# A change to a kernel

A Trainium2 kernel in raw Bass. Each change is traced through the code before it is run; then its result is given, and at the end why.

## The inputs

The reference program's inputs, by name, type and shape:

~~~text
L0_attn_hidden_states: float32 [2, 1024, 256]
L0_attn_Wq: float32 [256, 256]
L0_attn_Wk: float32 [256, 256]
L0_attn_Wv: float32 [256, 256]
L0_attn_Wo: float32 [256, 256]
L0_attn_splat_positions: float32 [16, 8, 16]
L0_attn_splat_directions: float32 [16, 8, 16]
L0_attn_splat_log_scales: float32 [16, 8]
L0_attn_splat_log_amplitudes: float32 [16, 8]
L0_attn_directional_strength: float32 []
L0_attn_position_sensitivity: float32 []
L0_attn_gsa_strength: float32 []
L0_ffn_gate_w: float32 [256, 768]
L0_ffn_up_w: float32 [256, 768]
L0_ffn_down_w: float32 [768, 256]
L0_ffn_gate_scale: float32 [768]
L0_ffn_up_scale: float32 [768]
L0_ffn_down_scale: float32 [256]
L1_attn_memory: float32 [256, 128]
L1_attn_Wq: float32 [1024, 256]
L1_attn_Wk: float32 [1024, 128]
L1_attn_Wv: float32 [1024, 128]
L1_attn_Wo: float32 [256, 1024]
L1_attn_log_beta: float32 [8]
L1_attn_g_state: float32 [256]
L1_attn_b_state: float32 [256]
L1_attn_g_mem: float32 [128]
L1_attn_b_mem: float32 [128]
L1_ffn_ln1_w: float32 [256]
L1_ffn_ln2_w: float32 [256]
L1_ffn_kv_d_w: float32 [256, 64]
L1_ffn_q_d_w: float32 [256, 64]
L1_ffn_k_u_w: float32 [64, 128]
L1_ffn_v_u_w: float32 [64, 256]
L1_ffn_q_u_w: float32 [64, 128]
L1_ffn_rope_k_w: float32 [256, 128]
L1_ffn_rope_q_w: float32 [64, 128]
L1_ffn_o_w: float32 [256, 256]
L1_ffn_sh_gate: float32 [256, 128]
L1_ffn_sh_up: float32 [256, 128]
L1_ffn_sh_down: float32 [128, 256]
L1_ffn_r_gate: float32 [7, 256, 128]
L1_ffn_r_up: float32 [7, 256, 128]
L1_ffn_r_down: float32 [7, 128, 256]
L1_ffn_router_w: float32 [256, 7]
L1_ffn_router_b: float32 [7]
~~~

## The kernel

This version passes the check below. Parts that the changes do not touch are left out, as marked.

~~~python
from collections import deque
from contextlib import ExitStack, contextmanager
from itertools import islice
import numpy as np
import concourse.bass as bass
from concourse import mybir
F32 = mybir.dt.float32
F32R = mybir.dt.float32r
BF16 = mybir.dt.bfloat16
U32 = mybir.dt.uint32
ALU = mybir.AluOpType
ACT = mybir.ActivationFunctionType
X_AXIS = mybir.AxisListType.X
P = 128
B, S, D = 2, 1024, 256
T = B * S
NT = T // P
DC = D // P
NB = T // 512
H, HD, NS = 16, 16, 8
QT = S // P
F0 = 768
FC = F0 // P
HH, NM = 8, 256
MC = NM // P
# ... lines 26 to 33 left out
class Kernel:
    def __init__(self, nc, ctx, ins, out):
        self.nc, self.ctx, self.ins, self.out = nc, ctx, ins, out
# ... lines 37 to 39 left out
        self.taken, self.free = [], []
        self.stage_end = self.sem("stage_end")
    def sem(self, name):
        self.n += 1
        if self.free:
            return self.free.pop()
        self.taken.append(self.ctx.enter_context(self.nc.semaphore(f"{name}_{self.n}")))
# ... lines 47 to 54 stand in the diff
    def sb(self, name, shape, dt=F32):
        self.n += 1
        return self.scopes[-1].enter_context(self.nc.sbuf_tensor(f"{name}_{self.n}", shape, dt))
    def sb_right(self, scope, name, shape, dt):
        self.n += 1
        return scope.enter_context(self.nc.sbuf_tensor(f"{name}_{self.n}", shape, dt, side="right"))
    def ps(self, name, shape, dt=F32):
        self.n += 1
        n = int(np.prod(shape[1:]))
        t = self.scopes[-1].enter_context(self.nc.psum_tensor(f"{name}_{self.n}", [P, -(-n // 512) * 512], dt))
        dims = "abcd"[:len(shape) - 1]
        return t[:, 0:n].rearrange(f"p ({' '.join(dims)}) -> p {' '.join(dims)}",
                                   **dict(zip(dims, shape[1:]))) if len(dims) > 1 else t[:, 0:n]
    @contextmanager
    def scope(self):
        with ExitStack() as s:
            self.scopes.append(s)
            yield s
            self.scopes.pop()
# ... lines 74 to 78 left out
    def dve(self, e):
        pass
    def pool(self, e):
        pass
    def sp(self, e):
        pass
class Steps:
    def __init__(self, sem):
        self.sem, self.n = sem, 0
    def __call__(self, instruction):
        instruction.then_inc(self.sem, 1)
        self.n += 1
        return self.n
def products(e, out, pairs):
    last = None
    for n, (lhsT, rhs) in enumerate(pairs):
        last = e.matmul(out, lhsT, rhs, start=n == 0, stop=n == len(pairs) - 1)
    return last
def three(wh, wl, xh, xl, chunks=DC):
# ... lines 98 to 101 left out
        k.ident = k.sb("ident", [P, P])
# ... lines 103 to 107 left out
    def pool(self, e):
        k, step = self.k, Steps(self.made)
        for t in (k.ident, k.identb, k.mask_q, k.mask_2q):
            step(e.memset(t[:], 0.0))
        step(e.memset(k.eps[:], EPS))
        e.wait_ge(self.made, step.n)
        for t in (k.ident, k.identb):
            step(e.affine_select(out=t[:], in_=t[:], compare_op=ALU.not_equal, fill=1.0, base=0, pattern=[[-1, P]],
                                 channel_multiplier=1))
        for t in (k.mask_q[:], k.mask_2q[:, :, P:2 * P]):
            step(e.affine_select(out=t, in_=t, compare_op=ALU.is_ge, fill=BIG, base=0, pattern=[[0, t.shape[1]], [-1, P]],
                                 channel_multiplier=1))
        e.wait_ge(self.made, step.n)
class Moments:
    def __init__(self, k, n=NT, d=D):
# ... lines 123 to 132 stand in the diff
        step(e.tensor_tensor(var[:], st[:, :, 2], st[:, :, 5], ALU.add))
        e.wait_ge(step.sem, step.n)
        step(e.tensor_scalar(mean[:], mean[:], 0.5, None, ALU.mult))
        step(e.tensor_tensor(half[:], half[:], half[:], ALU.mult))
# ... lines 137 to 146 stand in the diff
    def __init__(self, k, rest, rounding):
        self.k, self.rest, self.rounding = k, rest, rounding
        self.vals, self.xh, self.xl = k.vals, k.xh, k.xl
        with k.scope():
            self.wv, self.wvh, self.wvl = k.sb("wv", [P, DC, D]), k.sb("wvh", [P, DC, D], F32R), k.sb("wvl", [P, DC, D], F32R)
            self.m = Moments(k)
            self.xn = [k.sb("xn", [P, D]) for _ in range(2)]
# ... lines 154 to 161 stand in the diff
        e.dma_start(k.x[:, NT // 2:], k.ins["x_b"]).then_inc(self.x_loaded, 16)
        e.dma_start(self.wv[:], k.ins["wv0"]).then_inc(self.wv_loaded, 16)
        for n, (tile, name) in enumerate(zip(self.rounding.raw, ("gate_w", "up_w", "down_w"))):
            e.dma_start(tile[:], k.ins[name]).then_inc(self.rounding.loaded, 16)
            if n == 0:
                for weight, source in self.rest.weights():
                    e.dma_start(weight[:], k.ins[source]).then_inc(self.rest.loaded, 16)
        w = self.rounding
        for tile, name in ((w.gs, "gate_s"), (w.us, "up_s"), (w.dsc, "down_s")):
            e.dma_start(tile[:], k.ins[name]).then_inc(w.scales_loaded, 16)
    def pe(self, e):
        k = self.k
        e.wait_ge(self.wvl_made, 1)
        for t in range(NT + 1):
            p = t % 2
            if t < NT:
# ... lines 178 to 180 left out
                for c in range(DC):
                    turn = e.transpose(self.pt[p][:, c, :], self.xn[p][:, c * P:(c + 1) * P], k.ident[:])
                turn.then_inc(self.turned, 1)
            if t:
                ts = slice((t - 1) * P, t * P)
                if t >= 3:
                    e.wait_ge(self.v_out, t - 2)
                e.wait_ge(self.xl_made, t)
                products(e, self.pv[1 - p][:], [
                    (a[:, c, ts], w[:, c, :]) for c in range(DC)
                    for a, w in ((self.xh, self.wvh), (self.xh, self.wvl), (self.xl, self.wvh))
                ]).then_inc(self.v_in, 1)
# ... lines 193 to 199 stand in the diff
            if t < NT:
                e.wait_ge(self.turned, t + 1)
                e.activation(self.xh[:, :, t * P:(t + 1) * P], self.pt[t % 2][:], ACT.Copy).then_inc(self.xh_made, 1)
            if t:
                e.wait_ge(self.v_in, t)
                e.activation(self.vals[:, t - 1:t, :, 0:HD],
                             self.pv[1 - t % 2][:].rearrange("p (o h d) -> p o h d", o=1, h=H),
                             ACT.Copy).then_inc(self.v_out, 1)
# ... lines 208 to 214 stand in the diff
        step(e.reciprocal(self.m.var[:], self.m.var[:]))
        e.wait_ge(self.steps, step.n)
        for t in range(NT + 1):
            if t < NT:
                if t >= 2:
                    e.wait_ge(self.turned, t - 1)
                e.tensor_scalar(self.xn[t % 2][:], k.x[:, t, :], self.m.mean[:, t:t + 1], self.m.var[:, t:t + 1],
                                ALU.subtract, ALU.mult).then_inc(self.xn_made, 1)
            if t:
                ts = slice((t - 1) * P, t * P)
                e.wait_ge(self.xh_made, t)
                e.tensor_tensor(self.xl[:, :, ts], self.pt[1 - t % 2][:], f32(self.xh[:, :, ts]),
                                ALU.subtract).then_inc(self.xl_made, 1)
                self.rounding.some(e, 1)
    def pool(self, e):
        e.memset(self.vals[:], 0.0).then_inc(self.vals_clear, 1)
        e.wait_ge(self.vals_clear, 1)
        e.memset(self.vals[:, :, :, HD:HD + 1], 1.0).then_inc(self.vals_clear, 1)
class QueriesAndKeys(Stage):
# ... lines 234 to 236 left out
        self.xh, self.xl = k.xh, k.xl
        self.w, self.wh, self.wl = (k.sb(n, [P, DC, 2 * D], t) for n, t in (("w", F32), ("wh", F32R), ("wl", F32R)))
        self.pos, self.dirs, self.half = (k.sb(n, [P, DC, P]) for n in ("pos", "dirs", "half"))
# ... lines 240 to 256 left out
    def weights(self):
        return ((self.w, "wqk0"), (self.pos, "splat_pos"), (self.dirs, "splat_dir"), (self.half, "neg_half"),
                (self.ph, "pos_rows"), (self.dh, "dir_rows"), (self.sc, "splat_scalars"))
    def sp(self, e):
        k = self.k
        for n in range(self.ROUNDS):
            i, s = n // 2, n % 2
            scratch, cols = (k.rec_q, k.rec_k)[s], slice((i % 2) * 512, (i % 2) * 512 + 512)
# ... lines 265 to 340 left out
        b, step = self.b, Steps(self.b_steps)
# ... lines 342 to 351 left out
    def dve(self, e):
        q, step = self.cols, Steps(self.steps)
# ... lines 354 to 357 left out
        def split(n):
            i, s, scale = n // 2, n % 2, (HD ** -0.5, 1.0)[n % 2]
# ... lines 360 to 413 left out
class SwiGLUWeights:
# ... lines 415 to 418 left out
        self.loaded, self.scales_loaded, self.steps = k.sems("loaded scales_loaded steps")
        self.left = None
    def scratch(self, k):
        self.raw = [k.sb("raw", [P, DC * F0]) for _ in range(3)]
        self.unit = k.sb("unit", [P, DC * F0])
# ... lines 424 to 426 left out
        for _ in islice(self.left, count):
            pass
    def operations(self, e):
        unit, step = self.unit, Steps(self.steps)
# ... lines 431 to 456 left out
class SwiGLU(Stage):
# ... lines 458 to 460 left out
        self.xh, self.xl = k.xh, k.xl
# ... lines 462 to 464 left out
            self.py = [k.ps("py", [P, D]) for _ in range(2)]
# ... lines 466 to 469 left out
        self.gate_in, self.up_in, self.silu_made, self.fused, self.fh_made, self.fl_made, self.down_in, self.scaled, self.added = k.sems(
            "gate_in up_in silu_made fused fh_made fl_made down_in scaled added")
# ... lines 472 to 497 left out
    def free(self, m):
# ... lines 499 to 542 left out
    def pool(self, e):
        k = self.k
        for n in range(NT):
            e.wait_ge(self.scaled, n + 1)
            e.tensor_tensor(k.x[:, n, :], k.x[:, n, :], self.y[n % 2][:], ALU.add).then_inc(self.added, 1)
class Together(Stage):
    def __init__(self, *parts):
        self.parts = parts
    def pe(self, e):
        for part in self.parts:
            part.pe(e)
    def act(self, e):
        for part in self.parts:
            part.act(e)
    def dve(self, e):
        for part in self.parts:
            part.dve(e)
    def pool(self, e):
        for part in self.parts:
            part.pool(e)
    def sp(self, e):
        for part in self.parts:
            part.sp(e)
class AttentionOperands:
    def __init__(self, k, kinds, scope):
        self.kinds, self.nk = kinds, len(kinds)
        self.heads = 4 // self.nk
# ... lines 570 to 576 left out
        self.loaded = [k.sem("loaded") for _ in range(3)]
# ... lines 578 to 580 left out
        self.ks.append([k.sb("keys", [P, S], F32R) for _ in range(2)])
# ... lines 582 to 585 left out
    def load(self, k, e, g):
        p = g % 3
        for w, (_, tile, at, rows) in enumerate(self.of):
            u, q, keys = self.head(g, w), self.qs[p][:, w, :], self.ks[p][tile]
# ... lines 590 to 597 left out
class AttentionStart(Stage):
    def __init__(self, k, t):
        self.k, self.t = k, t
        self.ones_made, self.cleared = k.sems("ones_made cleared")
    def pool(self, e):
        for p in range(2):
            for tile in self.t.ks[p]:
                e.memset(f32(tile[:]), 1.0).then_inc(self.ones_made, 1)
    def dve(self, e):
        for p in range(2):
            for w in self.t.zeros:
                e.memset(f32(self.t.qs[p][:, w, :]), 0.0).then_inc(self.cleared, 1)
    def sp(self, e):
        e.wait_ge(self.cleared, 2 * len(self.t.zeros))
        e.wait_ge(self.ones_made, 4)
        for g in range(2):
            self.t.load(self.k, e, g)
class AttentionTiles:
    def __init__(self, k, operands):
        operands.third(k)
        self.negmax = [k.sb("negmax", [P, 2, 4, QT]) for _ in range(2)]
        self.rows = [k.sb("rows", [4 * QT, P], F32R) for _ in range(2)]
        self.probs = [k.sb("probs", [P, 4, 512]) for _ in range(4)]
        self.weighed = [k.sb("weighed", [P, 512]) for _ in range(2)]
        self.rec = [k.sb("rec", [P, 4, 4]) for _ in range(2)]
        self.tmp = [k.sb("tmp", [P, 4, 4, HD]) for _ in range(2)]
        self.px = [k.ps("px", [P, 2, 512]) for _ in range(2)]
        self.pss = [k.ps("pss", [P, 512]) for _ in range(3)]
        self.po = k.ps("po", [P, 512])
class Attention(Stage):
# ... lines 628 to 630 left out
        self.vals, self.heads = k.vals, k.heads
# ... lines 632 to 635 left out
        self.loaded = operands.loaded
# ... lines 637 to 645 left out
    def schedule(self):
# ... lines 647 to 650 left out
        for g in range(groups):
# ... lines 652 to 656 left out
            for what in self.ORDER if g else self.ORDER.replace("v", "", 2):
# ... lines 658 to 667 left out
                elif what in "dt":
                    of, half = halves[what].pop(0)
# ... lines 670 to 676 left out
    def width(self, i):
        half, j = self.blocks[i]
# ... lines 679 to 690 left out
        for what, g, _, _ in self.units:
# ... lines 692 to 707 left out
    def pe(self, e):
        k, tl, ops = self.k, self.t, self.ops
        places, scores, maxed = 0, 0, -1
        for what, g, w, arg in self.units:
# ... lines 712 to 715 left out
            if what == "max":
# ... lines 717 to 724 left out
                for first in range(0, number, self.in_bank(width)):
# ... lines 726 to 730 left out
                    for n in bank:
                        keys = ops.ks[p][ops.of[w + n][1]]
# ... lines 733 to 743 left out
            elif what == "scores":
                keys = ops.ks[p][ops.of[w][1]]
                half, j = self.blocks[arg]
# ... lines 747 to 755 left out
            elif what == "values":
                half, j = self.blocks[arg]
# ... lines 758 to 857 left out
class OutputProjection(Stage):
    def __init__(self, k, weight, into):
        self.k, self.weight, self.into = k, weight, into
        self.heads = k.heads
        with k.scope():
            self.w = k.sb("wo", [P, DC, D])
            self.o = [k.sb("o", [P, D]) for _ in range(4)]
            self.ot = [k.sb("ot", [P, DC, P]) for _ in range(4)]
            self.pt, self.py = [k.ps("pt", [P, DC, P]) for _ in range(4)], [k.ps("py", [P, D]) for _ in range(4)]
        self.loaded, self.o_made, self.turned, self.ot_made, self.y_in, self.added = k.sems(
            "loaded o_made turned ot_made y_in added")
# ... lines 869 to 871 left out
    def pe(self, e):
        k = self.k
        e.wait_ge(self.loaded, 16)
        for t in range(NT):
# ... lines 876 to 879 left out
            for c in range(DC):
                turn = e.transpose(self.pt[p][:, c, :], self.o[p][:, c * P:(c + 1) * P], k.ident[:])
# ... lines 882 to 886 left out
    def act(self, e):
        for t in range(NT):
            p = t % 4
            e.wait_ge(self.turned, t + 1)
            if t >= 4:
                e.wait_ge(self.y_in, t - 3)
            e.activation(self.ot[p][:], self.pt[p][:], ACT.Copy).then_inc(self.ot_made, 1)
    def dve(self, e):
        for t in range(NT):
            e.wait_ge(self.y_in, t + 1)
            e.tensor_tensor(self.into[:, t, :], self.into[:, t, :], self.py[t % 4][:], ALU.add).then_inc(self.added, 1)
    def pool(self, e):
        for t in range(NT):
            if t >= 4:
# ... lines 901 to 950 stand in the diff
                e.wait_ge(self.a_out, 2 * h)
                e.wait_ge(self.c_out, h)
            for n, (lhsT, rhs) in enumerate(((self.wq[:, h], self.kt[b][:]), (self.vt[b], self.kt[b][:]),
                                             (self.vt[b], self.wo[:, h]))):
                for m in range(2):
                    x = e.matmul(self.pa[n][:, m, :], lhsT[:, m * P:(m + 1) * P], rhs, start=True, stop=True)
# ... lines 957 to 1022 stand in the diff
    PAIRS = 8
    def __init__(self, k):
# ... lines 1025 to 1027 left out
        with k.scope():
# ... lines 1029 to 1036 left out
            self.st = [[k.sb("st", [P, self.PAIRS, 6]) for _ in range(2)] for _ in chains]
# ... lines 1038 to 1041 left out
            self.pt = [k.ps("pt", [P, 4, P]) for _ in range(2)]
# ... lines 1043 to 1048 left out
        self.neg_made, self.asked, self.root_made = ([k.sem(n) for _ in chains] for n in "neg_made asked root_made".split())
# ... lines 1050 to 1062 left out
        return self.sw[g % 5][:, i, h, c * P:(c + 1) * P]
    def sp(self, e):
        e.dma_start(self.gs[:], self.k.ins["g_state"]).then_inc(self.loaded, 16)
# ... lines 1066 to 1071 stand in the diff
            e.wait_ge(self.cut_made, n + 1)
            if n >= 2:
                e.wait_ge(self.wt_made, n - 1)
            for h in range(2):
                for c in range(2):
                    x = e.transpose(self.pt[n % 2][:, 2 * h + c, :], self.view(g, q)[:, h, c * P:(c + 1) * P], k.ident[:])
            x.then_inc(self.turned, 1)
# ... lines 1079 to 1116 left out
        for beat in self.beats():
# ... lines 1118 to 1126 left out
            for i in range(2):
                if self.ends(beat - 4):
                    result(beat - 4, i)
                if 0 <= beat - 3 < self.n:
# ... lines 1131 to 1136 stand in the diff
            e.wait_ge(self.neg_made[c], 4 * (g // 4) + r + 1)
            if n >= 7:
                e.wait_ge(self.ra_read, n - 6)
# ... lines 1140 to 1143 left out
        def root(g, r):
            c = g % 4
            e.wait_ge(self.asked[c], 3 * (g // 4) + r + 1)
            e.activation(self.root[c][:], self.z[c][0][:] if r == 0 else self.y[c][:], ACT.Sqrt).then_inc(self.root_made[c], 1)
# ... lines 1148 to 1165 left out
        for beat in self.beats():
            rounds = {r: g for g, r in self.rounds(beat)}
            last = {r: g for g, r in self.rounds(beat - 1)}
# ... lines 1169 to 1191 left out
            for q in range(self.PAIRS + 2):
# ... lines 1193 to 1196 left out
                if q == 4:
                    if w is not None:
                        scores(w, 1, 1)
# ... lines 1200 to 1205 stand in the diff
            e.memset(self.share[:, n:n + 1], -1.0 / (n + 1)).then_inc(self.consts, 1)
            e.memset(self.spread[:, n:n + 1], (n + 1) ** -0.5).then_inc(self.consts, 1)
        e.wait_ge(self.consts, 17)
# ... lines 1209 to 1242 left out
    def start(self, e, g, step):
        c = g % 4
        top, sums = self.top[c], self.sums
        e.wait_ge(self.top_made, 16 * (g + 1))
        step(e.tensor_tensor_scan(sums[:].rearrange("p h n -> p (h n)"), self.carry[:],
                                  top[:].rearrange("p h n -> p (h n)"), 0.0, ALU.mult, ALU.add))
        yield
        e.wait_ge(self.math, step.n)
        step(e.tensor_tensor(sums[:], sums[:], self.share[:].unsqueeze(1).to_broadcast([P, 16, 8]), ALU.mult))
        yield
        e.wait_ge(self.math, step.n)
        step(e.tensor_tensor(sums[:], sums[:], self.spread[:].unsqueeze(1).to_broadcast([P, 16, 8]), ALU.add))
        yield
        e.wait_ge(self.math, step.n)
        e.tensor_reduce(self.neg[c][:], sums[:], X_AXIS, ALU.min).then_inc(self.neg_made[c], 1)
    def newton(self, e, g, r, step, read_a, read_p):
        c = g % 4
        st = self.st[c][r % 2][:].rearrange("p q (h s) -> p (q h) s", h=2)
        old = self.st[c][1 - r % 2][:].rearrange("p q (h s) -> p (q h) s", h=2)
        m, m_old, z, z_old = st[:, :, 1], old[:, :, 1], self.z[c][r % 2][:], self.z[c][1 - r % 2][:]
        neg, m2, root, rec, move, inv2, w, y = (t[c][:] for t in (
# ... lines 1264 to 1333 left out
        if r < 2:
# ... lines 1335 to 1338 left out
            step(e.tensor_tensor(inv2, move, move, ALU.mult))
            at = step.n
            yield
# ... lines 1342 to 1347 stand in the diff
        e.wait_ge(self.loaded, 32)
        e.wait_ge(self.consts, 18)
        def finish(ops):
            for _ in ops:
                pass
        def moments(g, r, between):
            st = self.st[g % 4][r % 2]
# ... lines 1355 to 1419 left out
class NormalisedTranspose:
    def __init__(self, k, src, scale_col, features):
        self.k, self.src, self.scale_col, self.features = k, src, scale_col, features
        self.xh, self.xl = k.xh, k.xl
        with k.scope():
            self.xn = [k.sb("xn", [P, D]) for _ in range(4)]
            self.pt = [k.ps("pt", [P, DC, P]) for _ in range(4)]
        self.xn_made, self.turned, self.th_made, self.tl_made = k.sems("xn_made turned th_made tl_made")
# ... lines 1428 to 1435 left out
    def act(self, e):
        for t in range(NT):
            e.wait_ge(self.turned, t + 1)
            for c in range(DC):
                e.activation(self.xh[:, c, t * P:(t + 1) * P], self.pt[t % 4][:, c, :], ACT.Copy,
                             scale=self.features[:, c:c + 1]).then_inc(self.th_made, 1)
    def dve(self, e):
        k = self.k
        for i in range(NT // 4):
            for t in range(4 * i, 4 * i + 4):
                if t >= 4:
                    e.wait_ge(self.turned, t - 3)
                e.tensor_scalar(self.xn[t % 4][:], self.src[:, t, :], self.scale_col[:, t:t + 1], None,
                                ALU.mult).then_inc(self.xn_made, 1)
            for t in range(4 * i, 4 * i + 4):
                e.wait_ge(self.th_made, DC * (t + 1))
                for c in range(DC):
                    e.scalar_tensor_tensor(self.xl[:, c, t * P:(t + 1) * P], self.pt[t % 4][:, c, :],
                                           self.features[:, c:c + 1], f32(self.xh[:, c, t * P:(t + 1) * P]),
                                           ALU.mult, ALU.subtract).then_inc(self.tl_made, 1)
class LatentProjections(Stage):
    def __init__(self, k):
        self.k = k
        self.vals, self.xh, self.xl = k.vals, k.xh, k.xl
# ... lines 1460 to 1472 left out
            self.pa, self.pb = [k.ps("pa", [P, 512]) for _ in range(2)], [k.ps("pb", [P, 512]) for _ in range(2)]
            self.pv = [k.ps("pv", [P, D]) for _ in range(2)]
# ... lines 1475 to 1481 left out
        for n, src, _ in self.names:
# ... lines 1483 to 1530 left out
        for n, _, _ in self.names:
# ... lines 1532 to 1544 left out
    def dve(self, e):
        k = self.k
        e.wait_ge(self.loaded, 160)
        for m, (n, _, _) in enumerate(self.names):
# ... lines 1549 to 1554 left out
        for i in range(NB):
# ... lines 1556 to 1561 left out
            for n in range(4):
                b, m, scale = n % 2, 4 * i + n, HD ** -0.5 if n < 2 else 1.0
# ... lines 1564 to 1578 left out
class Experts(Stage):
    def __init__(self, k):
        self.k = k
        self.xh, self.xl = k.xh, k.xl
        with k.scope():
# ... lines 1584 to 1595 left out
            with k.scope():
                self.pl = [k.ps("pl", [P, 64]) for _ in range(2)]
                self.xs = [k.sb("xs", [P, DC, P]) for _ in range(2)]
            self.pg, self.pu = [k.ps("pg", [P, 512]) for _ in range(2)], [k.ps("pu", [P, 512]) for _ in range(2)]
            self.py = [k.ps("py", [P, D]) for _ in range(4)]
            self.sg = [k.sb("sg", [P, 512]) for _ in range(2)]
# ... lines 1602 to 1610 stand in the diff
            e.dma_start(tile[:], self.k.ins[name]).then_inc(self.loaded, 16)
        e.wait_ge(self.loaded, 96)
    def pe(self, e):
        k = self.k
        e.wait_ge(self.loaded, 96)
        self.norm.pe(e)
# ... lines 1617 to 1632 left out
        for m in range(NB * NE):
            i, n, b = m // NE, m % NE, m % 2
            x, w = slice(i * 512, i * 512 + 512), slice(n * P, (n + 1) * P)
            if m >= 2:
                e.wait_ge(self.silu_made, m - 1)
            products(e, self.pg[b][:], three(lambda c: self.gh[:, c, w], lambda c: self.gl[:, c, w],
                                             lambda c: self.xh[:, c, x], lambda c: self.xl[:, c, x])).then_inc(self.gate_in, 1)
            if m >= 2:
                e.wait_ge(self.fused, m - 1)
            products(e, self.pu[b][:], three(lambda c: self.uh[:, c, w], lambda c: self.ul[:, c, w],
                                             lambda c: self.xh[:, c, x], lambda c: self.xl[:, c, x])).then_inc(self.up_in, 1)
            if n:
                down(m - 1)
# ... lines 1646 to 1652 stand in the diff
        e.activation(self.uh[:], self.u[:], ACT.Copy).then_inc(self.uh_made, 1)
        self.norm.act(e)
        logits = self.probs[:, :, 0:NR]
        e.wait_ge(self.logits_out, NT)
        e.activation(logits, logits, ACT.Exp, scale=-1.0).then_inc(self.sig_made, 1)
        for m in range(NB * NE):
            b = m % 2
            e.wait_ge(self.gate_in, m + 1)
            if m >= 2:
                e.wait_ge(self.fused, m - 1)
            e.activation(self.sg[b][:], self.pg[b][:], ACT.Silu).then_inc(self.silu_made, 1)
    def route(self, e, step):
# ... lines 1665 to 1689 left out
        step(e.tensor_tensor(wts[:], wts[:], picked[:], ALU.add))
        e.wait_ge(self.steps, step.n)
        step(e.tensor_scalar(wts[:], wts[:], 0.125, None, ALU.mult))
        step(e.memset(total[:], 0.125))
# ... lines 1694 to 1703 stand in the diff
        e.tensor_tensor(self.gl[:], self.g[:], f32(self.gh[:]), ALU.subtract).then_inc(self.weights_lo, 1)
        e.wait_ge(self.uh_made, 1)
        e.tensor_tensor(self.ul[:], self.u[:], f32(self.uh[:]), ALU.subtract).then_inc(self.weights_lo, 1)
        e.wait_ge(self.steps, step.n)
        e.wait_ge(self.weights_lo, 2)
        self.norm.dve(e)
# ... lines 1710 to 1751 left out
class Reuse(Stage):
    def __init__(self, k, again):
        self.again = again
    def pool(self, e):
        for sem in self.again:
            e.sem_clear(sem)
class Store(Stage):
    def __init__(self, k):
        self.k, self.stored = k, k.sem("stored")
    def sp(self, e):
        e.dma_start(self.k.out, self.k.x[:]).then_inc(self.stored, 16)
        e.wait_ge(self.stored, 16)
def stages(k):
    first = k.used()
# ... lines 1766 to 1797 stand in the diff
        with k.scope():
            operands = AttentionOperands(k, ["std"], layer)
            out += [AttentionStart(k, operands), Attention(k, operands, AttentionTiles(k, operands))]
        out.append(OutputProjection(k, "lat_o", k.h))
    with k.scope():
        k.xh, k.xl = k.sb("xh", [P, DC, T], F32R), k.sb("xl", [P, DC, T], F32R)
# ... lines 1804 to 1840 left out
def layout(a):
# ... lines 1842 to 1878 left out
    def heads(w, plain):
# ... lines 1880 to 1907 left out
def kernel(**inputs):
# ... lines 1909 to 1912 left out
    ins = {n: nc.dram_tensor("in_" + n, a.shape, mybir.dt.from_np(a.dtype), kind="ExternalInput").ap()
# ... lines 1914 to 1918 left out
~~~

## The check

Each version is built for the chip and then run in the instruction-level simulator with its race detector on. The run must end, and the outputs must be finite and agree with the reference within bounds. A version can fail by a data race, a semaphore race, a deadlock, NaN or inf, wrong values, a read of memory that it has not written, or a refusal by the build. The simulator fills memory that was never written with NaN and refuses most reads of bytes that still belong to an earlier tile.

## Change 1, to the kernel above

~~~diff
--- before.py
+++ after.py
@@ -47,8 +47,8 @@
         return self.taken[-1]
     def used(self):
         return len(self.taken)
-    def give_back(self, first):
-        self.free = self.taken[first:]
+    def give_back(self, first, through):
+        self.free = self.taken[first:through]
         return list(self.free)
     def sems(self, names):
         return [self.sem(n) for n in names.split()]
@@ -123,10 +123,11 @@
         self.n, self.d = n, d
         self.st = k.sb("bn", [P, n, 6])
         self.mean, self.var, self.half = k.sb("mean", [P, n]), k.sb("var", [P, n]), k.sb("half", [P, n])
-    def dve(self, e, x, step):
+    def start(self, e, x, step, tiles):
+        for t in tiles:
+            step(e.bn_stats(self.st[:, t, :], x[:, t, :]))
+    def finish(self, e, step, done):
         st, mean, var, half = self.st, self.mean, self.var, self.half
-        for t in range(self.n):
-            step(e.bn_stats(st[:, t, :], x[:, t, :]))
         e.wait_ge(step.sem, step.n)
         step(e.tensor_tensor(mean[:], st[:, :, 1], st[:, :, 4], ALU.add))
         step(e.tensor_tensor(half[:], st[:, :, 1], st[:, :, 4], ALU.subtract))
@@ -137,10 +138,8 @@
         e.wait_ge(step.sem, step.n)
         step(e.tensor_scalar(half[:], half[:], 0.25, None, ALU.mult))
         e.wait_ge(step.sem, step.n)
-        step(e.scalar_tensor_tensor(var[:], var[:], 1.0 / self.d, half[:], ALU.mult, ALU.add))
-        e.wait_ge(step.sem, step.n)
-    def steps(self):
-        return self.n + 7
+        e.scalar_tensor_tensor(var[:], var[:], 1.0 / self.d, half[:], ALU.mult, ALU.add).then_inc(done, 1)
+        e.wait_ge(done, 1)
 def half_root(k, e, var):
     return e.activation(var[:], var[:], ACT.Sqrt, bias=k.eps[:])
 class FirstNorm(Stage):
@@ -154,8 +153,9 @@
             self.pt = [k.ps("pt", [P, DC, P]) for _ in range(2)]
             self.pv = [k.ps("pv", [P, D]) for _ in range(2)]
         (self.x_loaded, self.wv_loaded, self.wvh_made, self.wvl_made, self.steps, self.root_made, self.vals_clear,
-         self.xn_made, self.turned, self.xh_made, self.xl_made, self.v_in, self.v_out) = k.sems(
-            "x_loaded wv_loaded wvh_made wvl_made steps root_made vals_clear xn_made turned xh_made xl_made v_in v_out")
+         self.xn_made, self.turned, self.xh_made, self.xl_made, self.v_in, self.v_out, self.var_made) = k.sems(
+            "x_loaded wv_loaded wvh_made wvl_made steps root_made vals_clear xn_made turned xh_made xl_made v_in v_out "
+            "var_made")
     def sp(self, e):
         k = self.k
         e.dma_start(k.x[:, 0:NT // 2], k.ins["x_a"]).then_inc(self.x_loaded, 16)
@@ -193,7 +193,7 @@
     def act(self, e):
         e.wait_ge(self.wv_loaded, 16)
         e.activation(self.wvh[:], self.wv[:], ACT.Copy).then_inc(self.wvh_made, 1)
-        e.wait_ge(self.steps, NT + 7)
+        e.wait_ge(self.var_made, 1)
         half_root(self.k, e, self.m.var).then_inc(self.root_made, 1)
         e.wait_ge(self.vals_clear, 2)
         for t in range(NT + 1):
@@ -208,7 +208,8 @@
     def dve(self, e):
         k, step = self.k, Steps(self.steps)
         e.wait_ge(self.x_loaded, 32)
-        self.m.dve(e, k.x, step)
+        self.m.start(e, k.x, step, range(NT))
+        self.m.finish(e, step, self.var_made)
         e.wait_ge(self.wvh_made, 1)
         e.tensor_tensor(self.wvl[:], self.wv[:], f32(self.wvh[:]), ALU.subtract).then_inc(self.wvl_made, 1)
         e.wait_ge(self.root_made, 1)
@@ -901,50 +902,71 @@
                 e.wait_ge(self.turned, t - 3)
             e.tensor_copy(self.o[t % 4][:].rearrange("p (h d) -> p h d", h=H),
                           self.heads[:, t // QT * H:(t // QT + 1) * H, t % QT, :]).then_inc(self.o_made, 1)
-class HopfieldWeights(Stage):
+class OutputAndMemory(Stage):
     def __init__(self, k):
         self.k = k
+        self.heads = k.heads
         with k.scope():
+            self.w = k.sb("w", [P, DC, D])
+            self.o = [k.sb("o", [P, D]) for _ in range(4)]
+            self.ot = [k.sb("ot", [P, DC, P]) for _ in range(4)]
             self.mem = k.sb("mem", [P, MC, P])
             self.wq, self.wo = (k.sb(n, [P, HH, D]) for n in ("wq", "wo"))
             self.wk, self.wv = (k.sb(n, [P, HH, P]) for n in ("wk", "wv"))
             self.gm, self.bm, self.beta = k.sb("gm", [P, 1]), k.sb("bm", [P, 1]), k.sb("beta", [P, HH])
-            with k.scope():
-                self.mx, self.mh = Moments(k), Moments(k)
-            self.mm = Moments(k, MC, P)
+            self.mx, self.mh, self.mm = Moments(k), Moments(k), Moments(k, MC, P)
             self.mn, self.mt = k.sb("mn", [P, MC, P]), k.sb("mt", [P, NM])
-            self.pt = k.ps("pt", [P, NM])
             self.kt, self.vt = [k.sb("kt", [P, NM]) for _ in range(2)], [k.sb("vt", [P, NM]) for _ in range(2)]
+            self.py = [k.ps("py", [P, 2, D]) for _ in range(3)]
             self.pk, self.pv = k.ps("pk", [P, NM]), k.ps("pv", [P, NM])
             self.pa = [k.ps("pa", [P, 2, D]) for _ in range(3)]
-        (self.loaded, self.steps, self.roots, self.beta_made, self.beta_halved, self.mem_turned, self.mt_made, self.k_in,
-         self.v_in, self.kt_made, self.vt_made, self.folded, self.a_out, self.c_out) = k.sems(
-            "loaded steps roots beta_made beta_halved mem_turned mt_made k_in v_in kt_made vt_made folded a_out c_out")
-        norm = NT + 7
-        self.x_moments = norm
-        self.h_squares = norm + 1 + NT + norm + 4
-        self.mem_moments = self.h_squares + 2 + MC + 7
-        self.mem_normed = self.mem_moments + 1 + MC
+        (self.w_loaded, self.loaded, self.o_made, self.turned, self.ot_made, self.y_in, self.added, self.mem_steps,
+         self.mem_var, self.mem_root, self.beta_made, self.beta_halved, self.mem_normed, self.mem_turned, self.mt_made,
+         self.k_in, self.kt_made, self.vt_made, self.folded, self.a_out, self.c_out, self.x_steps, self.x_var,
+         self.x_root, self.h_made, self.h_steps, self.h_squares, self.h_roots) = k.sems(
+            "w_loaded loaded o_made turned ot_made y_in added mem_steps mem_var mem_root beta_made beta_halved mem_normed "
+            "mem_turned mt_made k_in kt_made vt_made folded a_out c_out x_steps x_var x_root h_made h_steps h_squares "
+            "h_roots")
     def sp(self, e):
-        for tile, name in ((self.mem, "memory"), (self.wq, "hop_q"), (self.wk, "hop_k"), (self.wv, "hop_v"),
-                           (self.wo, "hop_o"), (self.gm, "g_mem"), (self.bm, "b_mem"), (self.beta, "log_beta")):
+        e.dma_start(self.w[:], self.k.ins["wo0"]).then_inc(self.w_loaded, 16)
+        for tile, name in ((self.mem, "memory"), (self.gm, "g_mem"), (self.bm, "b_mem"), (self.beta, "log_beta"),
+                           (self.wk, "hop_k"), (self.wv, "hop_v"), (self.wq, "hop_q"), (self.wo, "hop_o")):
             e.dma_start(tile[:], self.k.ins[name]).then_inc(self.loaded, 16)
         e.wait_ge(self.loaded, 128)
     def pe(self, e):
         k = self.k
-        e.wait_ge(self.loaded, 128)
-        e.wait_ge(self.steps, self.mem_normed)
-        for m in range(MC):
-            turn = e.transpose(self.pt[:, m * P:(m + 1) * P], self.mn[:, m, :], k.ident[:])
-        turn.then_inc(self.mem_turned, 1)
-        e.wait_ge(self.mt_made, 1)
-        for h in range(HH):
-            b = h % 2
+        def turn(t):
+            e.wait_ge(self.o_made, t + 1)
+            if t >= 3:
+                e.wait_ge(self.added, t - 2)
+            for c in range(DC):
+                x = e.transpose(self.py[t % 3][:, 0, c * P:(c + 1) * P], self.o[t % 4][:, c * P:(c + 1) * P], k.ident[:])
+            x.then_inc(self.turned, 1)
+        def keys(h):
             if h:
                 e.wait_ge(self.kt_made, h)
                 e.wait_ge(self.vt_made, h)
-            e.matmul(self.pk[:], self.wk[:, h, :], self.mt[:], start=True, stop=True).then_inc(self.k_in, 1)
-            e.matmul(self.pv[:], self.wv[:, h, :], self.mt[:], start=True, stop=True).then_inc(self.v_in, 1)
+            e.matmul(self.pk[:], self.wk[:, h, :], self.mt[:], start=True, stop=True)
+            e.matmul(self.pv[:], self.wv[:, h, :], self.mt[:], start=True, stop=True).then_inc(self.k_in, 1)
+        e.wait_ge(self.w_loaded, 16)
+        turn(0)
+        for t in range(NT):
+            if t + 1 < NT:
+                turn(t + 1)
+            e.wait_ge(self.ot_made, t + 1)
+            products(e, self.py[t % 3][:, 1], [(self.ot[t % 4][:, c, :], self.w[:, c, :])
+                                               for c in range(DC)]).then_inc(self.y_in, 1)
+        e.wait_ge(self.mem_normed, MC)
+        for m in range(MC):
+            x = e.transpose(self.pa[0][:, 0, m * P:(m + 1) * P], self.mn[:, m, :], k.ident[:])
+        x.then_inc(self.mem_turned, 1)
+        e.wait_ge(self.loaded, 128)
+        e.wait_ge(self.mt_made, 1)
+        keys(0)
+        for h in range(HH):
+            b = h % 2
+            if h + 1 < HH:
+                keys(h + 1)
             e.wait_ge(self.kt_made, h + 1)
             e.wait_ge(self.vt_made, h + 1)
             if h:
@@ -957,66 +979,99 @@
             x.then_inc(self.folded, 1)
     def act(self, e):
         k = self.k
-        e.wait_ge(self.loaded, 128)
-        e.wait_ge(self.steps, self.x_moments)
-        half_root(k, e, self.mx.var).then_inc(self.roots, 1)
-        e.wait_ge(self.steps, self.h_squares)
-        half_root(k, e, k.hop_scale).then_inc(self.roots, 1)
-        half_root(k, e, k.rms).then_inc(self.roots, 1)
-        e.activation(self.beta[:], self.beta[:], ACT.Exp).then_inc(self.beta_made, 1)
-        e.wait_ge(self.steps, self.mem_moments)
-        half_root(k, e, self.mm.var).then_inc(self.roots, 1)
+        for t in range(NT):
+            if t == 12:
+                e.wait_ge(self.mem_var, 1)
+                half_root(k, e, self.mm.var).then_inc(self.mem_root, 1)
+                e.wait_ge(self.loaded, 128)
+                e.activation(self.beta[:], self.beta[:], ACT.Exp).then_inc(self.beta_made, 1)
+            e.wait_ge(self.turned, t + 1)
+            if t >= 4:
+                e.wait_ge(self.y_in, t - 3)
+            e.activation(self.ot[t % 4][:], self.py[t % 3][:, 0].rearrange("p (c q) -> p c q", c=DC),
+                         ACT.Copy).then_inc(self.ot_made, 1)
         e.wait_ge(self.beta_halved, 1)
-        for h in range(HH):
-            b = h % 2
+        def keys(h):
             e.wait_ge(self.k_in, h + 1)
             if h >= 2:
                 e.wait_ge(self.folded, h - 1)
-            e.activation(self.kt[b][:], self.pk[:], ACT.Copy, scale=self.beta[:, h:h + 1]).then_inc(self.kt_made, 1)
+            e.activation(self.kt[h % 2][:], self.pk[:], ACT.Copy, scale=self.beta[:, h:h + 1]).then_inc(self.kt_made, 1)
+        keys(0)
+        keys(1)
+        e.wait_ge(self.x_var, 1)
+        half_root(k, e, self.mx.var).then_inc(self.x_root, 1)
+        for h in range(HH):
             e.wait_ge(self.folded, h + 1)
             e.activation(k.to_scores[:, h], self.pa[0][:], ACT.Copy).then_inc(self.a_out, 1)
             e.activation(k.again[:, h], self.pa[1][:], ACT.Copy).then_inc(self.a_out, 1)
+            if h + 2 < HH:
+                keys(h + 2)
+        e.wait_ge(self.h_squares, 2)
+        half_root(k, e, k.hop_scale).then_inc(self.h_roots, 1)
+        half_root(k, e, k.rms).then_inc(self.h_roots, 1)
     def dve(self, e):
-        k, step = self.k, Steps(self.steps)
-        self.mx.dve(e, k.x, step)
-        e.wait_ge(self.roots, 1)
-        step(e.reciprocal(self.mx.var[:], self.mx.var[:]))
-        e.wait_ge(self.steps, step.n)
+        k = self.k
+        mem, of_x, of_h = Steps(self.mem_steps), Steps(self.x_steps), Steps(self.h_steps)
         for t in range(NT):
-            step(e.tensor_scalar(k.h[:, t, :], k.x[:, t, :], self.mx.mean[:, t:t + 1], self.mx.var[:, t:t + 1],
-                                 ALU.subtract, ALU.mult))
-        e.wait_ge(self.steps, step.n)
-        self.mh.dve(e, k.h, step)
-        mean, var = self.mh.mean, self.mh.var
-        step(e.tensor_copy(k.hop_mean[:], mean[:]))
-        step(e.tensor_copy(k.hop_scale[:], var[:]))
-        e.wait_ge(self.steps, step.n)
-        step(e.tensor_tensor(mean[:], mean[:], mean[:], ALU.mult))
-        e.wait_ge(self.steps, step.n)
-        step(e.tensor_tensor(k.rms[:], mean[:], var[:], ALU.add))
-        for n, root in enumerate((k.hop_scale, k.rms)):
-            e.wait_ge(self.roots, n + 2)
-            step(e.reciprocal(root[:], root[:]))
-        e.wait_ge(self.beta_made, 1)
-        e.tensor_scalar(self.beta[:], self.beta[:], 0.5, None, ALU.mult).then_inc(self.beta_halved, 1)
-        e.wait_ge(self.loaded, 128)
-        self.mm.dve(e, self.mem, step)
-        e.wait_ge(self.roots, 4)
-        step(e.reciprocal(self.mm.var[:], self.mm.var[:]))
-        e.wait_ge(self.steps, step.n)
-        for m in range(MC):
-            step(e.tensor_scalar(self.mn[:, m, :], self.mem[:, m, :], self.mm.mean[:, m:m + 1], self.mm.var[:, m:m + 1],
-                                 ALU.subtract, ALU.mult))
+            if t == 8:
+                e.wait_ge(self.loaded, 128)
+                self.mm.start(e, self.mem, mem, range(MC))
+                self.mm.finish(e, mem, self.mem_var)
+            if t == 14:
+                e.wait_ge(self.mem_root, 1)
+                mem(e.reciprocal(self.mm.var[:], self.mm.var[:]))
+                e.wait_ge(self.beta_made, 1)
+                e.tensor_scalar(self.beta[:], self.beta[:], 0.5, None, ALU.mult).then_inc(self.beta_halved, 1)
+                e.wait_ge(self.mem_steps, mem.n)
+                for m in range(MC):
+                    e.tensor_scalar(self.mn[:, m, :], self.mem[:, m, :], self.mm.mean[:, m:m + 1], self.mm.var[:, m:m + 1],
+                                    ALU.subtract, ALU.mult).then_inc(self.mem_normed, 1)
+            e.wait_ge(self.y_in, t + 1)
+            e.tensor_tensor(k.x[:, t, :], k.x[:, t, :], self.py[t % 3][:, 1], ALU.add).then_inc(self.added, 1)
+            if t:
+                e.wait_ge(self.added, t)
+                self.mx.start(e, k.x, of_x, [t - 1])
         e.wait_ge(self.mem_turned, 1)
-        e.tensor_scalar(self.mt[:], self.pt[:], self.gm[:], self.bm[:], ALU.mult, ALU.add).then_inc(self.mt_made, 1)
-        for h in range(HH):
-            b = h % 2
-            e.wait_ge(self.v_in, h + 1)
+        e.tensor_scalar(self.mt[:], self.pa[0][:, 0], self.gm[:], self.bm[:], ALU.mult, ALU.add).then_inc(self.mt_made, 1)
+        e.wait_ge(self.added, NT)
+        self.mx.start(e, k.x, of_x, [NT - 1])
+        def keys(h):
+            e.wait_ge(self.k_in, h + 1)
             if h >= 2:
                 e.wait_ge(self.folded, h - 1)
-            e.tensor_copy(self.vt[b][:], self.pv[:]).then_inc(self.vt_made, 1)
+            e.tensor_copy(self.vt[h % 2][:], self.pv[:]).then_inc(self.vt_made, 1)
+        keys(0)
+        self.mx.finish(e, of_x, self.x_var)
+        keys(1)
+        e.wait_ge(self.x_root, 1)
+        of_x(e.reciprocal(self.mx.var[:], self.mx.var[:]))
+        e.wait_ge(self.x_steps, of_x.n)
+        for h in range(HH):
+            for t in (2 * h, 2 * h + 1):
+                e.tensor_scalar(k.h[:, t, :], k.x[:, t, :], self.mx.mean[:, t:t + 1], self.mx.var[:, t:t + 1],
+                                ALU.subtract, ALU.mult).then_inc(self.h_made, 1)
             e.wait_ge(self.folded, h + 1)
             e.tensor_copy(k.to_out[:, h], self.pa[2][:]).then_inc(self.c_out, 1)
+            if h + 2 < HH:
+                keys(h + 2)
+            e.wait_ge(self.h_made, 2 * h + 2)
+            self.mh.start(e, k.h, of_h, [2 * h, 2 * h + 1])
+        self.mh.finish(e, of_h, self.h_squares)
+        mean, var = self.mh.mean, self.mh.var
+        of_h(e.tensor_copy(k.hop_mean[:], mean[:]))
+        of_h(e.tensor_tensor(mean[:], mean[:], mean[:], ALU.mult))
+        of_h(e.tensor_copy(k.hop_scale[:], var[:]))
+        e.wait_ge(self.h_steps, of_h.n)
+        e.tensor_tensor(k.rms[:], mean[:], var[:], ALU.add).then_inc(self.h_squares, 1)
+        for n, root in enumerate((k.hop_scale, k.rms)):
+            e.wait_ge(self.h_roots, n + 1)
+            of_h(e.reciprocal(root[:], root[:]))
+    def pool(self, e):
+        for t in range(NT):
+            if t >= 4:
+                e.wait_ge(self.turned, t - 3)
+            e.tensor_copy(self.o[t % 4][:].rearrange("p (h d) -> p h d", h=H),
+                          self.heads[:, t // QT * H:(t // QT + 1) * H, t % QT, :]).then_inc(self.o_made, 1)
 class Hopfield(Stage):
     CHAINS, GROUPS, STEPS, ROUNDS = 4, 2, 3, 3
     BY_ACT = 4
@@ -1066,6 +1121,7 @@
         e.dma_start(self.bs[:], self.k.ins["b_state"]).then_inc(self.loaded, 16)
         e.wait_ge(self.loaded, 32)
     def pe(self, e):
+        e.drain()
         k = self.k
         def turn(g, q):
             n = 8 * g + q
@@ -1131,6 +1187,7 @@
                     for q in range(4 * i, 4 * i + 4):
                         turn(beat - 3, q)
     def act(self, e):
+        e.drain()
         ra = 0
         def relus(g, r, q, n):
             c = g % 4
@@ -1200,6 +1257,7 @@
                     if 1 in rounds:
                         root(rounds[1], 1)
     def pool(self, e):
+        e.drain()
         k = self.k
         e.memset(self.carry[:], 1.0).then_inc(self.consts, 1)
         for n in range(8):
@@ -1342,6 +1400,7 @@
             e.wait_ge(self.math, at)
             step(e.reciprocal(inv2, inv2))
     def dve(self, e):
+        e.drain()
         k = self.k
         step = Steps(self.math)
         self.bn_a, self.bn_p = 0, 0
@@ -1602,9 +1661,9 @@
             self.hz = [k.sb("hz", [P, 512]) for _ in range(2)]
         (self.loaded, self.steps, self.root_made, self.gh_made, self.uh_made, self.weights_lo, self.xs_made,
          self.logits_in, self.logits_out, self.sig_made, self.gate_in, self.up_in, self.silu_made, self.fused,
-         self.h_added, self.y_in, self.y_read) = k.sems(
+         self.h_added, self.y_in, self.y_read, self.var_made, self.squares_made) = k.sems(
             "loaded steps root_made gh_made uh_made weights_lo xs_made logits_in logits_out sig_made gate_in up_in "
-            "silu_made fused h_added y_in y_read")
+            "silu_made fused h_added y_in y_read var_made squares_made")
     def sp(self, e):
         for tile, name in ((self.g, "moe_gate"), (self.u, "moe_up"), (self.dw, "moe_down"), (self.rw, "router_w"),
                            (self.rb, "router_b"), (self.ln2, "ln2_w")):
@@ -1646,7 +1705,7 @@
             if n == NE - 1:
                 down(m)
     def act(self, e):
-        e.wait_ge(self.steps, NT + 9)
+        e.wait_ge(self.squares_made, 1)
         half_root(self.k, e, self.k.rms).then_inc(self.root_made, 1)
         e.wait_ge(self.loaded, 96)
         e.activation(self.gh[:], self.g[:], ACT.Copy).then_inc(self.gh_made, 1)
@@ -1694,10 +1753,11 @@
         e.wait_ge(self.steps, step.n)
     def dve(self, e):
         k, step = self.k, Steps(self.steps)
-        self.m.dve(e, k.h, step)
+        self.m.start(e, k.h, step, range(NT))
+        self.m.finish(e, step, self.var_made)
         step(e.tensor_tensor(self.m.mean[:], self.m.mean[:], self.m.mean[:], ALU.mult))
         e.wait_ge(self.steps, step.n)
-        step(e.tensor_tensor(k.rms[:], self.m.mean[:], self.m.var[:], ALU.add))
+        e.tensor_tensor(k.rms[:], self.m.mean[:], self.m.var[:], ALU.add).then_inc(self.squares_made, 1)
         e.wait_ge(self.root_made, 1)
         step(e.reciprocal(k.rms[:], k.rms[:]))
         e.wait_ge(self.gh_made, 1)
@@ -1766,32 +1826,37 @@
     k.rec_q = k.nc.dram_tensor("rec_q", [B * H, REC, S], F32, kind="Internal").ap()
     k.rec_k = k.nc.dram_tensor("rec_k", [B * H, REC, S], F32, kind="Internal").ap()
     k.x = k.sb("x", [P, NT, D])
+    k.vals = k.sb("vals", [P, NT, H, 32])
+    place = k.vals[:].rearrange("p t h d -> p (t h d)")
+    k.h, half = place[:, 0:NT * D].rearrange("p (t d) -> p t d", t=NT), place[:, NT * D:]
+    k.hop_mean, k.hop_scale, k.rms = k.sb("hop_mean", [P, NT]), k.sb("hop_scale", [P, NT]), k.sb("rms", [P, NT])
     out = [Constants(k)]
-    k.blend = k.sb("blend", [P, 4, 4])
+    with ExitStack() as kept:
+        with k.scope():
+            k.blend = k.sb("blend", [P, 4, 4])
+            with ExitStack() as held:
+                with k.scope():
+                    k.xh, k.xl = k.sb("xh", [P, DC, T], F32R), k.sb("xl", [P, DC, T], F32R)
+                    weights = SwiGLUWeights(k)
+                    with k.scope():
+                        weights.scratch(k)
+                        rest = QueriesAndKeys(k, weights)
+                        out += [FirstNorm(k, rest, weights), rest]
+                    operands = AttentionOperands(k, ["gsa", "std"], held)
+                    out.append(Together(AttentionStart(k, operands), SwiGLU(k, weights)))
+                k.heads = k.sb("heads", [P, B * H, QT, HD])
+                with k.scope():
+                    out.append(Attention(k, operands, AttentionTiles(k, operands)))
+            k.to_scores = half.rearrange("p (h m n) -> p h m n", h=HH, m=2)
+            k.again, k.to_out = (k.sb_right(kept, n, [P, HH, 2, NM], F32) for n in ("again", "to_out"))
+            through = k.used()
+            last = OutputAndMemory(k)
+            out.append(Together(last, Reuse(k, k.give_back(first, through))))
+        with k.scope():
+            out.append(Hopfield(k))
+    k.heads = half.rearrange("p (u t d) -> p u t d", u=B * H, t=QT)
     with k.scope() as layer:
         k.vals = k.sb("vals", [P, NT, H, 32])
-        with k.scope():
-            k.xh, k.xl = k.sb("xh", [P, DC, T], F32R), k.sb("xl", [P, DC, T], F32R)
-            weights = SwiGLUWeights(k)
-            with k.scope():
-                weights.scratch(k)
-                rest = QueriesAndKeys(k, weights)
-                out += [FirstNorm(k, rest, weights), rest]
-            operands = AttentionOperands(k, ["gsa", "std"], layer)
-            out.append(Together(AttentionStart(k, operands), SwiGLU(k, weights)))
-        k.heads = k.sb("heads", [P, B * H, QT, HD])
-        with k.scope():
-            out.append(Attention(k, operands, AttentionTiles(k, operands)))
-        out.append(OutputProjection(k, "wo0", k.x))
-        out.append(Reuse(k, k.give_back(first)))
-    k.h = k.sb("h", [P, NT, D])
-    k.hop_mean, k.hop_scale, k.rms = k.sb("hop_mean", [P, NT]), k.sb("hop_scale", [P, NT]), k.sb("rms", [P, NT])
-    with k.scope():
-        k.to_scores, k.again, k.to_out = (k.sb(n, [P, HH, 2, NM]) for n in ("to_scores", "again", "to_out"))
-        out += [HopfieldWeights(k), Hopfield(k)]
-    with k.scope() as layer:
-        k.vals = k.sb("vals", [P, NT, H, 32])
-        k.heads = k.sb("heads", [P, B * H, QT, HD])
         with k.scope():
             k.xh, k.xl = k.sb("xh", [P, DC, T], F32R), k.sb("xl", [P, DC, T], F32R)
             out.append(LatentProjections(k))
~~~

### Trace

1. The diff in order.
- `give_back(first, through)` slices `taken`.
- `Moments.dve` becomes `start` and `finish`. The last write goes to a `done` semaphore, and `steps()` is removed.
- FirstNorm gains `var_made`.
- `OutputAndMemory` merges the first output projection with HopfieldWeights. It touches `py`, `pk`, `pv`, `pa` and 28 semaphores.
- Hopfield gains four `e.drain()` calls.
- Experts gains `var_made` and `squares_made`.
- `stages` places `k.h`, `to_scores` and the later `heads` inside an outer `k.vals`, and puts `again` and `to_out` on the right side.

2. Moments counts. The old total was NT bn_stats plus 7: mean, half, var, mean*0.5, half*half, half*0.25, var. Now `steps` gets NT+6 and `done` gets 1. In FirstNorm, ACT waits `var_made` 1, which only the final `scalar_tensor_tensor` raises. The reciprocal then makes `step.n` NT+7, matching real increments. In Experts, `rms` raises `squares_made` after a wait on the squared mean, so ACT roots a finished `rms`. Some Experts lines are left out; any fixed count in them cannot be judged.

3. PSUM space. `py` is 3 tiles of [P,2,256] fp32, 2 KiB each, so 3 banks. `pk` and `pv` take one bank each after padding, and `pa` takes 3. The sum is 8 of 8 banks, which fits.

4. The projection pipeline on `py`. PE runs turn(0), turn(1), product 0, turn(2), product 1, turn(3). Turn(3) rewrites bank 0 and waits `added` 1, so DVE has read tile 0. ACT's read of `py[0][:,0]` ended earlier, because product 0 waited `ot_made` 1. Could product 0 in `[:,1]` collide with ACT in the same bank? The same `ot_made` wait closes it. At t=8, turn(9) needs `added` 7, given by tile 6, whose product is already issued. At the end, turn(15) needs `added` 13. `start=True` clears bits over the whole bank, but the Trainium skill's PSUM page says bits and not data, and the transposed half is already consumed.

5. The SBUF rings there. Pool writes `o[t%4]` at t=4 after `turned` 1, so tile 0 is transposed. ACT writes `ot[0]` at t=4 after `y_in` 1, so product 0 has finished. Both rings hold at t=15, with `turned` 12 and `y_in` 12.

6. Is there a cycle through the memory work? DVE at t=8 needs only `loaded` 128, then raises `mem_var`. ACT at t=12 waits `mem_var` 1, already issued ahead of DVE's tile 8 wait. DVE at t=14 waits `mem_root` and `beta_made`, both issued by ACT before its own tile 12 copy. No link points back. `mem_steps` reaches 2+6+1=9 before `mn` is made, and `mem_normed` reaches 2=MC.

7. Memory transpose. Two 128-column transposes fill `pa[0][:,0]`, exactly 256 columns. DVE reads after `mem_turned` 1. PE's keys(0) waits `mt_made`, and `loaded` 128 covers `wk`, `wv`, `wq`, `wo`. The first fold into `pa[0]` also comes after `mt_made`.

8. The head pipeline.
- keys(0) raises `k_in` 1 on the second matmul. The tensor engine page states matmuls complete in program order, so `pk` is ready too.
- At h=0, PE issues keys(1) after `kt_made` 1 and `vt_made` 1. Both follow from `k_in` 1, ACT's after `beta_halved`.
- DVE gives `vt_made` 1, then `x_var`, then waits `k_in` 2. ACT does keys(1), then waits `x_var` and gives `x_root`. No circle forms.
- At h=3, PE issues keys(4) on `kt_made` 4 and `vt_made` 4, then needs `a_out` 6 and `c_out` 3, all given after fold 2.
- ACT keys(4) writes `kt[0]` after `folded` 3, when head 2 has been read.
- At h=7 no further keys are issued; `a_out` 14 and `c_out` 7 were reached after head 6.

9. Moments of x and h. Tile t-1 is read after `added` t, and the last one after `added` 16, so `x_steps` is 16 before `finish`. At h=0 `k.h` tiles 0 and 1 are written, and bn_stats waits `h_made` 2; at h=7 it waits 16. The scalars `mean` and `var` follow `x_root` and the `x_steps` wait.

10. Tail. `tensor_copy(k.hop_mean, mean)` is followed without a wait by `mean*mean`. Is that a hazard? It is a write after a read on one engine. The Vector engine page says the next op does not start until the pipe empties, but also that a next op that is not held starts earlier. Its stale-data warning concerns a read after a write, and it is silent on a write after a read. The in-place multiply reads only the `mean` that `finish` had waited for. `k.rms` waits `h_steps`, which covers the square and both copies. ACT then waits `h_squares` 2 before rooting `hop_scale` and `rms`. `h_squares` 1 can be met only by the variance. The last reciprocals have no local wait; stage-end lines are left out, and the old `c_out` copy also ended its stage unwaited, so they must rest on that barrier.

11. Aliases. `place` has 16*16*32=8192 elements. `k.h` takes 4096 and `half` 4096, which is 8*2*256 for `to_scores` and 32*8*16 for `heads`. `vals` is last used by Attention, before `k.h` or `to_scores` is written. The live first `heads` is a separate tile, so ACT's `to_scores` writes do not touch Pool's source. The later `heads` view replaces `to_scores` only after Hopfield. `again` and `to_out` enter the right side after `held` has closed.

12. Space. Attention phases grow by only 192 bytes (three [P,16] fp32 tiles); the total cannot be formed. The merged stage is about 137 KiB. The latent phase still holds x, h, vals and heads in 80 KiB. `blend` ends earlier; whether the latent Attention reads it is in omitted lines.

13. Semaphore reuse. `through` is taken before `OutputAndMemory(k)`, so its 28 names are outside the cleared list while `free` is still empty. Pool clears only earlier stages' semaphores, and Hopfield picks them up one stage later. The total cannot be formed.

14. Weighing. No printed wait lacks its increment, no bank is shared unordered, and each new operand is legal: Pool only touches SBUF. The riskiest new access is turn(t) writing a bank that ACT and DVE both read, closed by `e.wait_ge(self.added, t - 2)`. The unwaited `mean` overwrite comes second. The forecast is that the version passes.

Verdict before the run: it passes the check (chance of passing: 77 in 100).

### Result

The version passed the check. It also gave the right result on a Trainium2 chip.

## Why change 1 passed

A near version failed with a data race:

~~~text
PsumBankConflict: PSUM bank conflict (core 0): Activation READ(pk_258) and the earlier DVE READ(pk_258) both use PSUM bank 4, partitions 0-31, and nothing orders them: the earlier instruction is DVE instruction #739 and engine Activation is only synchronized with DVE instructions through #737.
Prior Instruction I-19861 : DVE TensorCopy wait:S[k_in_277]>=1 out=[dt.float32@vt_252_set:[[256, 128], [1, 256]]] in=[dt.float32@pk_258_set+256:[[512, 128], [1, 256]]]  update:S[vt_made_279]++1
[cut]
~~~

From that version to this one (the hunks that bear on the fault; 9 others are left out):

~~~diff
--- before.py
+++ after.py
@@ -918,6 +918,6 @@
             self.mn, self.mt = k.sb("mn", [P, MC, P]), k.sb("mt", [P, NM])
             self.kt, self.vt = [k.sb("kt", [P, NM]) for _ in range(2)], [k.sb("vt", [P, NM]) for _ in range(2)]
-            self.py = [k.ps("py", [P, 2, D]) for _ in range(4)]
-            self.pk = k.ps("pk", [P, 2, NM])
+            self.py = [k.ps("py", [P, 2, D]) for _ in range(3)]
+            self.pk, self.pv = k.ps("pk", [P, NM]), k.ps("pv", [P, NM])
             self.pa = [k.ps("pa", [P, 2, D]) for _ in range(3)]
         (self.w_loaded, self.loaded, self.o_made, self.turned, self.ot_made, self.y_in, self.added, self.mem_steps,
@@ -938,8 +938,8 @@
         def turn(t):
             e.wait_ge(self.o_made, t + 1)
-            if t >= 4:
-                e.wait_ge(self.added, t - 3)
+            if t >= 3:
+                e.wait_ge(self.added, t - 2)
             for c in range(DC):
-                x = e.transpose(self.py[t % 4][:, 0, c * P:(c + 1) * P], self.o[t % 4][:, c * P:(c + 1) * P], k.ident[:])
+                x = e.transpose(self.py[t % 3][:, 0, c * P:(c + 1) * P], self.o[t % 4][:, c * P:(c + 1) * P], k.ident[:])
             x.then_inc(self.turned, 1)
         def keys(h):
@@ -947,6 +947,6 @@
                 e.wait_ge(self.kt_made, h)
                 e.wait_ge(self.vt_made, h)
-            e.matmul(self.pk[:, 0], self.wk[:, h, :], self.mt[:], start=True, stop=True)
-            e.matmul(self.pk[:, 1], self.wv[:, h, :], self.mt[:], start=True, stop=True).then_inc(self.k_in, 1)
+            e.matmul(self.pk[:], self.wk[:, h, :], self.mt[:], start=True, stop=True)
+            e.matmul(self.pv[:], self.wv[:, h, :], self.mt[:], start=True, stop=True).then_inc(self.k_in, 1)
         e.wait_ge(self.w_loaded, 16)
         turn(0)
@@ -996,5 +996,5 @@
             if h >= 2:
                 e.wait_ge(self.folded, h - 1)
-            e.activation(self.kt[h % 2][:], self.pk[:, 0], ACT.Copy, scale=self.beta[:, h:h + 1]).then_inc(self.kt_made, 1)
+            e.activation(self.kt[h % 2][:], self.pk[:], ACT.Copy, scale=self.beta[:, h:h + 1]).then_inc(self.kt_made, 1)
         keys(0)
         keys(1)
@@ -1040,5 +1040,5 @@
             if h >= 2:
                 e.wait_ge(self.folded, h - 1)
-            e.tensor_copy(self.vt[h % 2][:], self.pk[:, 1]).then_inc(self.vt_made, 1)
+            e.tensor_copy(self.vt[h % 2][:], self.pv[:]).then_inc(self.vt_made, 1)
         keys(0)
         self.mx.finish(e, of_x, self.x_var)
~~~

The easiest place to break was the head pipeline. After `k_in` reaches h+1, ACT copies K into `kt` and DVE copies V into `vt`, and neither waits for the other. The line that keeps this safe is `self.pk, self.pv = k.ps("pk", [P, NM]), k.ps("pv", [P, NM])`, because `ps` rounds each tensor up to 512 fp32, one whole 2 KiB bank.

The near version had `self.pk = k.ps("pk", [P, 2, NM])`, which put both halves in one bank. The message names DVE's copy from `pk_258_set+256` into `vt_252`, waiting `k_in` at least 1, against an ACT read of `pk_258` in bank 4. The ACT instruction is not named. It is likely `keys(0)`, since PE's `keys(1)` waits `vt_made` 1 and so orders any later ACT read of `pk`.

The columns were disjoint and both accesses were reads. The rule comes from the message and the Trainium skill's PSUM page: two engines may not be unordered on one bank and quadrant, reads included. That page has measured errors and wrong data for ScalarE read with VectorE read, so the hazard is real on the chip; the near version there is not run.

The extra bank comes from `py`: 4+1+3 banks became 3+2+3, still 8. The ring of three is kept safe by `e.wait_ge(self.added, t - 2)`.

The trace in hindsight. Step 3 decided it: "`pk` and `pv` take one bank each after padding", total 8. No step then says that the ACT and DVE copies are unordered and need those separate banks. Step 8 traces them only for cycles and reuse, and step 14 ranks the `py` ring as riskiest, so the real risk is closed by a general statement.

Step 12 is off: "about 137 KiB". The printed tiles sum to about 139 KiB (96 for x, vals, heads, `again` and `to_out`, about 42 for the stage, the rest `ident` and small tiles), before masks.

Steps 2, 10, 11, 12 and 13 rest partly on left-out lines: Experts' fixed counts, the stage end, the last use of `vals`, `blend`, space and semaphore totals. The pass settles these for this build and its checks.

To carry over. When PSUM tiles are packed or split, list every pair of engines that use them, above all those released by the same semaphore, and check that their reads, not just their writes, fall in different banks or quadrants or are ordered. Then re-add the bank total and recheck any ring that was shortened to pay for it.
